# Splitting the transpose handshake into row and column halves, with row-0 degree sums and tail-row loads rearranged

A Trainium2 kernel in raw Bass, reviewed for correctness before it was run.

## The reference

~~~python
import numpy as np
import jax
import jax.numpy as jnp
def _softmax(x, axis=-1):
    return jax.nn.softmax(x, axis=axis)
def _gelu(x):
    return jax.nn.gelu(x, approximate=True)
def _silu(x):
    return jax.nn.silu(x)
def _sigmoid(x):
    return jax.nn.sigmoid(x)
def _layernorm(x, axis=-1, eps=1e-05):
    m = jnp.mean(x, axis=axis, keepdims=True)
    v = jnp.var(x, axis=axis, keepdims=True)
    return (x - m) / jnp.sqrt(v + eps)
def _scatter_add(tgt, idx, src, axis=0):
    return tgt.at[idx].add(src)
def _segment_sum(src, seg, n):
    return jax.ops.segment_sum(src, seg, n)
kernel_name = 'mk_adj_preln_d1_adj_r2_f6f162'
def setup_inputs(seed: int=0):
    np.random.seed(seed)
    _w = jnp.asarray
    def _rec_inputs():
        import jax
        import jax.numpy as jnp
        _gk = jax.random.key(seed)
        x = 7.22e-05 + 1 * jax.random.normal(jax.random.fold_in(_gk, 1), (1354, 512), jnp.float32)
        _a = jax.random.bernoulli(jax.random.fold_in(_gk, 2), 0.00295421, (1354, 1354))
        _a = jnp.logical_or(_a, jnp.swapaxes(_a, -1, -2))
        _a = jnp.logical_or(_a, jnp.eye(1354, dtype=bool))
        _af = _a.astype(jnp.float32)
        _d = jnp.maximum(_af.sum(-1), 1.0) ** (-0.5)
        _af = _af * _d[..., :, None] * _d[..., None, :]
        adj = _af
        return (x, adj)
    x, adj = _rec_inputs()
    def _L0_gnn_setup():
        import jax, jax.numpy as jnp
        import numpy as np
        N = 4096
        D = 512
        def adjacent_mat(adj):
            adj = adj + jnp.eye(adj.shape[0], dtype=adj.dtype)
            deg = jnp.sum(adj, axis=1)
            dinv = jnp.where(deg > 0, deg ** (-0.5), 0.0).astype(adj.dtype)
            return dinv[:, None] * adj * dinv[None, :]
        key = jax.random.key(seed)
        k1, k2 = jax.random.split(key)
        x = jax.random.normal(k1, (N, D), dtype=jnp.float32)
        Coefficient2 = 1e-08 * jnp.ones((N, N), dtype=jnp.float32)
        A = jax.random.uniform(k2, (N, N), dtype=jnp.float32)
        return {'x': x, 'Coefficient2': Coefficient2, 'A': A}
    _L0_gnn_all = _L0_gnn_setup()
    _L0_gnn_in = {k: v for k, v in _L0_gnn_all.items() if k in ()}
    del _L0_gnn_all
    return {'x': x, 'adj': adj}
def reference(x, adj):
    import jax
    import jax.numpy as jnp
    def _L0_gnn_ref(x, Coefficient2, A):
        import jax, jax.numpy as jnp
        import numpy as np
        N = 4096
        D = 512
        def adjacent_mat(adj):
            adj = adj + jnp.eye(adj.shape[0], dtype=adj.dtype)
            deg = jnp.sum(adj, axis=1)
            dinv = jnp.where(deg > 0, deg ** (-0.5), 0.0).astype(adj.dtype)
            return dinv[:, None] * adj * dinv[None, :]
        A_c = jax.lax.stop_gradient(A)
        adj = adjacent_mat((A_c + A_c.T) * 0.5)
        y = Coefficient2 @ adj
        y = y @ x
        return y
    h = jnp.maximum(_layernorm(x, axis=-1), 0.0)
    x = x + _L0_gnn_ref(h, adj, adj)
    return x
_drawn_inputs = setup_inputs
def setup_inputs(seed=0):
    import zlib
    import numpy as np
    out = dict(_drawn_inputs(seed))
    spreads = {}
    factors = {}
    for name, (base, spread) in spreads.items():
        noise = np.random.default_rng([zlib.crc32(name.encode()), seed]).standard_normal(out[name].shape)
        drawn = base * np.exp(spread * noise) if base else spread * noise
        out[name] = jnp.asarray(drawn.astype(out[name].dtype))
    for name, factor in factors.items():
        out[name] = (out[name] * factor).astype(out[name].dtype)
    return out
~~~

## The kernel before

This version passed the check below.

~~~python
import concourse.bass as bass
from concourse import mybir
from contextlib import ExitStack
WARM_UP = 0
CFG = ([0, 2, 2] + [1] * 8, 1, 2, 3)
def graph_layer(nc: bass.Bass, x: bass.AP, A: bass.AP, out: bass.AP):
    f32 = mybir.dt.float32
    f32r = mybir.dt.float32r
    ALU = mybir.AluOpType
    ACT = mybir.ActivationFunctionType
    AX = mybir.AxisListType
    P = 128
    N, D = x.shape
    NB = -(-N // P)
    TAIL = N - (NB - 1) * P
    T64 = 64
    LO = 6
    HALVES = ((0, LO), (LO, NB))
    NHI = NB - LO
    NSEQ = NHI + NB
    SLOTS = 4
    EPS = 1e-5
    ACT_G, DVE_A, DVE_B, DVE_C = CFG
    TINY = 1.1754943508222875e-38
    SECOND = [*range(LO, NB - 2), NB - 1, NB - 2]
    TAIL_AT = SECOND.index(NB - 1)
    def size(i):
        return TAIL if i == NB - 1 else P
    def end(i):
        return min(i * P, N)
    CUTS = ((0, 4), (4, 6), (6, 9), (9, NB))
    GROUPS = [[(max(a, n), b) for a, b in CUTS if b > n] for n in range(NB)]
    FIRST = [sum(len(g) for g in GROUPS[:n]) for n in range(NB + 1)]
    below = [max(a, n + 1) < b for n in range(NB) for a, b in GROUPS[n]]
    BELOW = [sum(below[:q]) for q in range(len(below) + 1)]
    LOW = [FIRST[n] + sum(b <= LO for a, b in GROUPS[n]) for n in range(NB)]
    PARTS = [1 + FIRST[n + 1] - LOW[n] + (n > LO) for n in range(NB)]
    EARLY = FIRST[2]
    PLACES = {4: (0, 5, 10, 15), 3: (0, 6, 12), 2: (0, 6), 1: (0,)}
    LATE = (8, 11, 14, 17)
    DUP = P - TAIL
    MIX = 3 * TAIL - P
    X, Y = NB - 1, NB
    def chunk(s, half):
        return NB - 1 if s == half == 0 else NB + 2 * s + half
    def step_chunk(k):
        return k if k < NB - 1 else NB
    ctx = ExitStack()
    with ctx:
        def sb(name, shape, dt):
            return ctx.enter_context(nc.sbuf_tensor(name, shape, dt))
        def sem(name):
            return ctx.enter_context(nc.semaphore(name))
        def next_offset():
            return -(-nc.sbuf_base // 32) * 32
        def at(name, shape, dt, offset):
            return nc.alloc_sbuf_tensor_at(name, shape, dt, offset=offset)
        z_at = next_offset()
        sb("zone_z", [P, NB * 2 * D], f32)
        g_at = next_offset()
        sb("zone_g", [P, NB * 2 * D], f32)
        lo_bytes = (NB + 1) * LO * P * 4
        A_lo = at("A_lo", [P, NB + 1, LO * P], f32, z_at)
        x_in = at("x_in", [P, 2, D], f32, z_at + lo_bytes)
        xr = at("xr", [P, 2, D], f32, z_at + lo_bytes + 2 * D * 4)
        z = at("z", [P, NB, 2, D], f32r, z_at)
        g = at("g", [P, NB, 2, D], f32r, g_at)
        x_res = at("x_res", [P, NB, D], f32, g_at)
        y_out = at("y_out", [P, NB, D], f32, g_at + NB * D * 4)
        A_hi = sb("A_hi", [P, NB + 1, N - LO * P], f32)
        AT = sb("AT", [P, NB + 1, N], f32)
        ring = sb("ring", [P, SLOTS, 2, LO * P], f32r)
        rest_tail = sb("rest_tail", [P, D], f32r)
        minus_rests = sb("minus_rests", [P, 1], f32)
        ident = sb("ident", [P, P], f32)
        neg_half = sb("neg_half", [P, 2], f32)
        stats = sb("stats", [P, NB, 6], f32)
        moments = sb("moments", [P, NB, 2], f32)
        sums = sb("sums", [P, NB, 4], f32)
        degree = sb("degree", [P, NB], f32)
        positive = sb("positive", [P, NB], f32)
        base = sb("base", [P, NB, 2], f32)
        power = sb("power", [P, NB, 2], f32)
        g_scale = sb("g_scale", [P, NB], f32)
        z_scale = sb("z_scale", [P, NB], f32)
        bank = [ctx.enter_context(nc.psum_tensor(f"bank{b}", [P, D], f32)) for b in range(8)]
        load_lo = [sem(f"load_lo{n}") for n in range(LO)]
        load_hi = [sem(f"load_hi{n}") for n in range(NB - 1)]
        x_done = [sem(f"x_done{n}") for n in range(NB)]
        res_done = sem("res_done")
        tail_lo_done = sem("tail_lo_done")
        tail_hi_done = sem("tail_hi_done")
        tail_at_done = sem("tail_at_done")
        tail_g_done = sem("tail_g_done")
        tail_z_done = sem("tail_z_done")
        minus_ones = sem("minus_ones")
        minus_ready = sem("minus_ready")
        out_done = sem("out_done")
        ident_zero = sem("ident_zero")
        ident_ready = sem("ident_ready")
        exponent_ready = sem("exponent_ready")
        transposed = sem("transposed")
        row_stored = sem("row_stored")
        at_stored = sem("at_stored")
        eye_added = sem("eye_added")
        c_added = sem("c_added")
        r_added = sem("r_added")
        heads = sem("heads")
        rests = sem("rests")
        chunk_used = sem("chunk_used")
        sums_ready = sem("sums_ready")
        stats_ready = sem("stats_ready")
        moments_ready = sem("moments_ready")
        var_ready = sem("var_ready")
        xr_ready = sem("xr_ready")
        degree_ready = sem("degree_ready")
        base_ready = sem("base_ready")
        power_ready = sem("power_ready")
        scale_ready = sem("scale_ready")
        g_head = sem("g_head")
        g_ready = sem("g_ready")
        z_scale_ready = sem("z_scale_ready")
        z_head = sem("z_head")
        drained = sem("drained")
        def S_blocks(rows, i0, i1):
            if i1 <= LO:
                return A_lo[:, rows, i0 * P:end(i1)]
            return A_hi[:, rows, i0 * P - LO * P:end(i1) - LO * P]
        def slots_of(s):
            return [chunk(s, half) % SLOTS for half in range(2)]
        def column(s):
            i = SECOND[s] if s < NHI else s - NHI
            cols = size(i)
            if s < NHI:
                return (lambda ks, r: A_hi[0:r, ks, (i - LO) * P:(i - LO) * P + cols]), cols
            return (lambda ks, r: AT[0:r, ks, i * P:i * P + cols]), cols
        LAST_IN = [max(q for q in range(EARLY) if (q + 3) % 4 == pair) for pair in range(LO // 2)]
        def group_banks(q):
            pair = 3 if q >= EARLY else (q + 3) % 4
            return bank[2 * pair], bank[2 * pair + 1]
        steps = [(n, j, FIRST[n] + j, a, b) for n in range(NB) for j, (a, b) in enumerate(GROUPS[n])]
        NQ = len(steps)
        def groups_of(n):
            return [s for s in steps if s[0] == n]
        full = (NB - 1) * P
        TAIL_PARTS = ((0, T64), (T64, TAIL))
        def row_block(n, i0, i1):
            return S_blocks(n, i0, i1), A[n * P:(n + 1) * P, i0 * P:end(i1)]
        def column_block(n, i0, i1):
            return (S_blocks(slice(i0, i1), n, n + 1),
                    A[i0 * P:i1 * P, n * P:(n + 1) * P].rearrange("(k p) c -> p k c", p=P))
        def tail_rows(i0, i1):
            return [(S_blocks(NB - 1, i0, i1)[p0:p1], A[full + p0:full + p1, i0 * P:end(i1)])
                    for p0, p1 in TAIL_PARTS]
        def loads_lo(n):
            found = [row_block(n, n, LO)]
            if n + 1 < LO:
                found.append(column_block(n, n + 1, LO))
            return found
        def loads_hi(n):
            found = [row_block(n, max(n, LO), NB)]
            if n + 1 < NB - 1:
                found.append(column_block(n, max(n + 1, LO), NB - 1))
            if n == 0:
                found += tail_rows(0, 1)
            if n == 1:
                found += tail_rows(1, LO) + tail_rows(LO, NB)
            return found
        block = ctx.enter_context(nc.Block())
        @block.sync
        def _(sp):
            for n in range(NB - 1):
                if n < LO:
                    for dst, src in loads_lo(n):
                        sp.dma_start(dst, src).then_inc(load_lo[n], 16)
                if n < 2:
                    sp.dma_start(x_in[:, n, :], x[n * P:(n + 1) * P, :]).then_inc(x_done[n], 16)
                for dst, src in loads_hi(n):
                    sp.dma_start(dst, src).then_inc(load_hi[n], 16)
            def repeat_tail(t, done):
                for dst, block, src in ((slice(TAIL, P), X, slice(0, DUP)), (slice(0, T64), Y, slice(0, T64)),
                                        (slice(T64, TAIL), Y, slice(T64, TAIL)),
                                        (slice(TAIL, MIX), Y, slice(DUP, TAIL))):
                    sp.dma_start(t[dst, block, :], t[src, X, :]).then_inc(done, 16)
            sp.wait_ge(r_added, BELOW[FIRST[LO]])
            repeat_tail(A_lo, tail_lo_done)
            sp.wait_ge(c_added, NQ)
            sp.wait_ge(r_added, BELOW[NQ])
            sp.wait_ge(sums_ready, NB - 1 - LO)
            repeat_tail(A_hi, tail_hi_done)
            sp.wait_ge(g_ready, NB)
            sp.dma_start(g[TAIL:P, NB - 1, 0, :].bitcast(f32),
                         rest_tail[0:DUP, :].bitcast(f32)).then_inc(tail_g_done, 16)
            sp.dma_start(g[TAIL:MIX, NB - 1, 1, :].bitcast(f32),
                         rest_tail[DUP:TAIL, :].bitcast(f32)).then_inc(tail_g_done, 16)
            sp.wait_ge(row_stored, NQ)
            sp.wait_ge(at_stored, BELOW[NQ])
            repeat_tail(AT, tail_at_done)
            sp.wait_ge(drained, TAIL_AT + 1)
            sp.dma_start(z[TAIL:P, NB - 1, 0, :].bitcast(f32),
                         rest_tail[0:DUP, :].bitcast(f32)).then_inc(tail_z_done, 16)
            sp.dma_start(z[TAIL:MIX, NB - 1, 1, :].bitcast(f32),
                         rest_tail[DUP:TAIL, :].bitcast(f32)).then_inc(tail_z_done, 16)
            sp.wait_ge(chunk_used, chunk(NHI, 0))
            sp.dma_start(x_res[:, 0:NB - 1, :], x[0:full, :].rearrange("(k p) d -> p k d", p=P)
                         ).then_inc(res_done, 16)
            for p0, p1 in TAIL_PARTS:
                sp.dma_start(x_res[p0:p1, NB - 1, :], x[full + p0:full + p1, :]).then_inc(res_done, 16)
            with sp.Fori(0, NB - 1) as m:
                sp.wait_ge(drained, NHI + 1 + m)
                sp.dma_start(out[bass.ds(m * P, P), :], y_out[:, bass.ds(m, 1), :].rearrange("p o d -> p (o d)")
                             ).then_inc(out_done, 16)
            sp.wait_ge(drained, NSEQ)
            for p0, p1 in TAIL_PARTS:
                sp.dma_start(out[full + p0:full + p1, :], y_out[p0:p1, NB - 1, :]).then_inc(out_done, 16)
            sp.wait_ge(out_done, (NB + 1) * 16)
        @block.gpsimd
        def _(pool):
            nc.gpsimd.memset(ident[:], 0.0).then_inc(ident_zero, 1)
            nc.gpsimd.memset(neg_half[:], -0.5).then_inc(exponent_ready, 1)
            pool.wait_ge(ident_zero, 1)
            nc.gpsimd.affine_select(out=ident[:], in_=ident[:], compare_op=ALU.not_equal, fill=1.0, base=0,
                                    pattern=[[-1, P]], channel_multiplier=1).then_inc(ident_ready, 1)
            nc.gpsimd.memset(minus_rests[:], -1.0).then_inc(minus_ones, 1)
            pool.wait_ge(minus_ones, 1)
            nc.gpsimd.affine_select(out=minus_rests[:], in_=minus_rests[:], compare_op=ALU.is_gt, fill=0.0,
                                    base=TAIL, pattern=[[0, 1]], channel_multiplier=-1).then_inc(minus_ready, 1)
            pool.wait_ge(exponent_ready, 1)
            def add_columns(n, groups):
                for _, _, q, a, b in groups:
                    a = max(a, n + 1)
                    if a >= b:
                        continue
                    pool.wait_ge(at_stored, BELOW[q + 1])
                    parts = []
                    if b > a and min(b, NB - 1) > a:
                        parts.append((P, slice(a, min(b, NB - 1))))
                    if b == NB:
                        parts.append((TAIL, slice(NB - 1, NB)))
                    for r, ks in parts:
                        blocks = S_blocks(ks, n, n + 1)[0:r]
                        last = nc.gpsimd.tensor_tensor(blocks, blocks, AT[0:r, ks, n * P:(n + 1) * P], ALU.add)
                    last.then_inc(r_added, 1)
            def powers(n):
                r = size(n)
                pool.wait_ge(var_ready, n + 1)
                pool.wait_ge(base_ready, n + 1)
                nc.gpsimd.tensor_tensor(power[0:r, n, :], base[0:r, n, :], neg_half[0:r, :],
                                        ALU.pow).then_inc(power_ready, 1)
            add_columns(0, groups_of(0)[:2])
            powers(0)
            add_columns(0, groups_of(0)[2:])
            add_columns(1, groups_of(1))
            for n in range(1, NB):
                powers(n)
                if n + 1 < NB:
                    add_columns(n + 1, groups_of(n + 1))
        @block.scalar
        def _(act):
            def store_group(n, _, q, a, b):
                act.wait_ge(transposed, q + 1)
                row_bank, col_bank = group_banks(q)
                nc.scalar.copy(AT[0:size(n), n, a * P:end(b)],
                               row_bank[0:size(n), 0:end(b) - a * P]).then_inc(row_stored, 1)
                a2, full_end = max(a, n + 1), min(b, NB - 1)
                if a2 < b:
                    blocks = col_bank[:, :].rearrange("p (k c) -> p k c", c=P)
                    if full_end > a2:
                        last = nc.scalar.copy(AT[:, a2:full_end, n * P:(n + 1) * P],
                                              blocks[:, a2 - a:full_end - a, :])
                    if b == NB:
                        last = nc.scalar.copy(AT[0:TAIL, NB - 1, n * P:(n + 1) * P], blocks[0:TAIL, NB - 1 - a, :])
                    last.then_inc(at_stored, 1)
            def head_lo(n):
                r, c = P, step_chunk(n)
                act.wait_ge(c_added, LOW[n])
                if n > 0:
                    act.wait_ge(r_added, BELOW[FIRST[n]])
                if n == NB - 1:
                    act.wait_ge(tail_lo_done, 64)
                if c >= SLOTS:
                    act.wait_ge(chunk_used, c - SLOTS + 1)
                nc.scalar.activation(ring[0:r, c % SLOTS, 0, :], A_lo[0:r, n, :], ACT.Copy,
                                     accum_out=sums[0:r, n, 0:1]).then_inc(heads, 1)
            def sum_below(n):
                r, w = size(n), (n - LO) * P
                nc.scalar.activation(A_hi[0:r, n, 0:w], A_hi[0:r, n, 0:w], ACT.Copy,
                                     accum_out=sums[0:r, n, PARTS[n] - 1:PARTS[n]]).then_inc(sums_ready, 1)
            def head_g(n):
                r = size(n)
                act.wait_ge(scale_ready, n + 1)
                for part in (0,) if n < NB - 1 else (0, 1):
                    nc.scalar.activation(g[0:r, n, part, :], xr[0:r, n % 2, :], ACT.Copy,
                                         scale=g_scale[0:r, n:n + 1]).then_inc(g_head, 1)
                if n + 2 < NB:
                    for p0, p1 in ((0, P),) if n + 2 < NB - 1 else TAIL_PARTS:
                        act.dma_start(x_in[p0:p1, n % 2, :], x[(n + 2) * P + p0:(n + 2) * P + p1, :]
                                      ).then_inc(x_done[n + 2], 16)
            for group in groups_of(0):
                if group[3] == LO:
                    head_lo(0)
                store_group(*group)
            others = groups_of(1)[2:]
            for group in groups_of(1)[:2]:
                store_group(*group)
            head_g(0)
            for group in others:
                store_group(*group)
            def head_half(c, slot, half, source, cols):
                k0, k1 = HALVES[half]
                act.wait_ge(chunk_used, c - SLOTS + 1)
                v = ring[:, slot, 0, 0:(k1 - k0) * P].rearrange("p (k c) -> p k c", c=P)
                nc.scalar.copy(v[:, :, 0:cols], source(slice(k0, k1), P)).then_inc(heads, 1)
            def head_of(s, halves=(0, 1)):
                for half in halves:
                    head_half(chunk(s, half), slots_of(s)[half], half, *column(s))
            for n in range(1, NB):
                if n == NB - 1:
                    head_of(0, (0,))
                head_lo(n)
                if n > LO:
                    sum_below(n)
                todo = groups_of(n + 1) if n + 1 < NB else []
                for group in todo[:ACT_G[n]]:
                    store_group(*group)
                head_g(n)
                for group in todo[ACT_G[n]:]:
                    store_group(*group)
            act.wait_ge(sums_ready, NB - 1 - LO)
            act.wait_ge(tail_hi_done, 64)
            head_of(0, (1,))
            head_of(1)
            def z_evac(i, src):
                r = size(i)
                for part in (0,) if i < NB - 1 else (0, 1):
                    nc.scalar.activation(z[0:r, i, part, :], src[0:r, :], ACT.Copy,
                                         scale=z_scale[0:r, i:i + 1]).then_inc(z_head, 1)
            act.wait_ge(chunk_used, NB + 1)
            act.wait_ge(rests, NB + 1)
            act.wait_ge(g_ready, NB)
            act.wait_ge(z_scale_ready, 1)
            for i in range(LO):
                z_evac(i, bank[i])
            for s in range(2, 2 + NHI):
                if s == NHI:
                    act.wait_ge(tail_at_done, 64)
                head_of(s)
                act.wait_ge(chunk_used, chunk(s - 2, 2))
                z_evac(SECOND[s - 2], bank[6 + (s - 2) % 2])
            with act.Fori(0, (NSEQ - 1 - (2 + NHI)) // 2) as it:
                for odd in range(2):
                    s0 = 2 + NHI + odd
                    for half in range(2):
                        head_half(chunk(s0, half) + 4 * it, slots_of(s0)[half], half,
                                  lambda ks, r: AT[0:r, ks, bass.ds((s0 - NHI + 2 * it) * P, P)], P)
            head_of(NSEQ - 1)
        @block.vector
        def _(dve):
            def statistics(n):
                r = size(n)
                dve.wait_ge(x_done[n], 16 if n < NB - 1 else 32)
                nc.vector.bn_stats(stats[0:r, n, :], x_in[0:r, n % 2, :]).then_inc(stats_ready, 1)
            def mean_and_variance(n):
                r = size(n)
                dve.wait_ge(stats_ready, n + 1)
                nc.vector.bn_aggr(moments[0:r, n, :], stats[0:r, n, :]).then_inc(moments_ready, 1)
            def centre(n):
                r = size(n)
                dve.wait_ge(moments_ready, n + 1)
                nc.vector.tensor_scalar(base[0:r, n, 0:1], moments[0:r, n, 1:2], EPS, None,
                                        ALU.add).then_inc(var_ready, 1)
                nc.vector.tensor_scalar(xr[0:r, n % 2, :], x_in[0:r, n % 2, :], moments[0:r, n, 0:1], 0.0,
                                        ALU.subtract, ALU.max).then_inc(xr_ready, 1)
            def add_group(n, _, q, a, b):
                r = size(n)
                dve.wait_ge(row_stored, q + 1)
                if a == n:
                    diag = S_blocks(n, n, n + 1)[0:r]
                    nc.vector.scalar_tensor_tensor(out=diag, in0=ident[0:r, 0:r], scalar=2.0, in1=diag,
                                                   op0=ALU.mult, op1=ALU.add).then_inc(eye_added, 1)
                    dve.wait_ge(eye_added, n + 1)
                blocks = S_blocks(n, a, b)[0:r]
                if b <= LO:
                    last = nc.vector.tensor_tensor(blocks, blocks, AT[0:r, n, a * P:end(b)], ALU.add)
                else:
                    part = 1 + q - LOW[n]
                    last = nc.vector.scalar_tensor_tensor(out=blocks, in0=blocks, scalar=1.0,
                                                          in1=AT[0:r, n, a * P:end(b)], op0=ALU.mult, op1=ALU.add,
                                                          accum_out=sums[0:r, n, part:part + 1])
                last.then_inc(c_added, 1)
            def degrees(n):
                r = size(n)
                dve.wait_ge(heads, step_chunk(n) + 1)
                dve.wait_ge(c_added, FIRST[n + 1])
                if n > LO:
                    dve.wait_ge(sums_ready, n - LO)
                nc.vector.reduce_sum(degree[0:r, n:n + 1], sums[0:r, n, 0:PARTS[n]], AX.X).then_inc(degree_ready, 1)
                dve.wait_ge(degree_ready, n + 1)
                nc.vector.tensor_scalar(positive[0:r, n:n + 1], degree[0:r, n:n + 1], 0.0, None, ALU.is_gt)
                nc.vector.tensor_scalar(base[0:r, n, 1:2], degree[0:r, n:n + 1], 0.5, TINY,
                                        ALU.mult, ALU.max).then_inc(base_ready, 1)
            def mixed_tail(dst, head, source):
                return nc.vector.scalar_tensor_tensor(out=dst, in0=head, scalar=minus_rests[0:MIX, :], in1=source,
                                                      op0=ALU.mult, op1=ALU.add)
            def rest_lo(n):
                c = step_chunk(n)
                dve.wait_ge(heads, c + 1)
                if n < NB - 1:
                    nc.vector.tensor_tensor(ring[:, c % SLOTS, 1, :], A_lo[:, n, :],
                                            ring[:, c % SLOTS, 0, :].bitcast(f32), ALU.subtract).then_inc(rests, 1)
                else:
                    mixed_tail(ring[0:MIX, c % SLOTS, 1, :], ring[0:MIX, c % SLOTS, 0, :].bitcast(f32),
                               A_lo[0:MIX, Y, :]).then_inc(rests, 1)
            def scale_g(n):
                r = size(n)
                dve.wait_ge(power_ready, n + 1)
                dve.wait_ge(base_ready, n + 1)
                nc.vector.tensor_scalar(g_scale[0:r, n:n + 1], power[0:r, n, 1:2], positive[0:r, n:n + 1],
                                        power[0:r, n, 0:1], ALU.mult, ALU.mult).then_inc(scale_ready, 1)
            def rest_g(n):
                r = size(n)
                dve.wait_ge(g_head, n + 1)
                dst = g[0:r, n, 1, :] if n < NB - 1 else rest_tail[0:TAIL, :]
                nc.vector.scalar_tensor_tensor(out=dst, in0=xr[0:r, n % 2, :],
                                               scalar=g_scale[0:r, n:n + 1], in1=g[0:r, n, 0, :].bitcast(f32),
                                               op0=ALU.mult, op1=ALU.subtract).then_inc(g_ready, 1)
            def rest_half(c, slot, half, source, cols):
                k0, k1 = HALVES[half]
                dve.wait_ge(heads, c + 1)
                v = ring[:, slot, :, 0:(k1 - k0) * P].rearrange("p t (k c) -> p t k c", c=P)
                kf = min(k1, NB - 1)
                last = nc.vector.tensor_tensor(v[:, 1, 0:kf - k0, 0:cols], source(slice(k0, kf), P),
                                               v[:, 0, 0:kf - k0, 0:cols].bitcast(f32), ALU.subtract)
                if k1 == NB:
                    last = mixed_tail(v[0:MIX, 1, kf - k0, 0:cols], v[0:MIX, 0, kf - k0, 0:cols].bitcast(f32),
                                      source(Y, MIX))
                last.then_inc(rests, 1)
            def rest_of(s, halves=(0, 1)):
                for half in halves:
                    rest_half(chunk(s, half), slots_of(s)[half], half, *column(s))
            dve.wait_ge(ident_ready, 1)
            dve.wait_ge(minus_ready, 1)
            todo = groups_of(0)
            for group in todo[:2]:
                add_group(*group)
            statistics(0)
            mean_and_variance(0)
            centre(0)
            for group in todo[2:]:
                add_group(*group)
            degrees(0)
            rest_lo(0)
            scale_g(0)
            rest_g(0)
            todo = groups_of(1)
            for group in todo:
                add_group(*group)
            statistics(1)
            mean_and_variance(1)
            centre(1)
            for n in range(1, NB):
                if n == NB - 1:
                    rest_of(0, (0,))
                degrees(n)
                rest_lo(n)
                scale_g(n)
                todo = groups_of(n + 1) if n + 1 < NB else []
                for group in todo[:DVE_A]:
                    add_group(*group)
                rest_g(n)
                if n + 1 < NB:
                    for group in todo[DVE_A:DVE_B]:
                        add_group(*group)
                    statistics(n + 1)
                    for group in todo[DVE_B:DVE_C]:
                        add_group(*group)
                    mean_and_variance(n + 1)
                    for group in todo[DVE_C:]:
                        add_group(*group)
                    centre(n + 1)
            nc.vector.scalar_tensor_tensor(out=z_scale[:, 0:NB - 1], in0=power[:, 0:NB - 1, 1], scalar=0.5,
                                           in1=positive[:, 0:NB - 1], op0=ALU.mult, op1=ALU.mult)
            nc.vector.scalar_tensor_tensor(out=z_scale[0:TAIL, NB - 1:], in0=power[0:TAIL, NB - 1:, 1], scalar=0.5,
                                           in1=positive[0:TAIL, NB - 1:], op0=ALU.mult,
                                           op1=ALU.mult).then_inc(z_scale_ready, 1)
            def z_rest(i, src, so_far):
                r = size(i)
                dst = z[0:r, i, 1, :]
                if i == NB - 1:
                    dve.wait_ge(tail_g_done, 32)
                    dst = rest_tail[0:r, :]
                dve.wait_ge(z_head, so_far)
                last = nc.vector.scalar_tensor_tensor(out=dst, in0=src[0:r, :],
                                                      scalar=z_scale[0:r, i:i + 1],
                                                      in1=z[0:r, i, 0, :].bitcast(f32),
                                                      op0=ALU.mult, op1=ALU.subtract)
                return last
            rest_of(0, (1,))
            rest_of(1)
            for i in range(LO):
                z_rest(i, bank[i], i + 1)
            for s in range(2, 2 + NHI):
                rest_of(s)
                z_rest(SECOND[s - 2], bank[6 + (s - 2) % 2],
                       LO + s - 1 + (s - 2 >= TAIL_AT)).then_inc(drained, 1)
            dve.wait_ge(res_done, 48)
            def result(m, slot, r=P):
                dst = y_out[0:r, bass.ds(m, 1), :].rearrange("p o d -> p (o d)")
                res = x_res[0:r, bass.ds(m, 1), :].rearrange("p o d -> p (o d)")
                nc.vector.tensor_tensor(dst, bank[slot][0:r, :], res,
                                        ALU.add).then_inc(drained, 1)
            with dve.Fori(0, (NSEQ - 1 - (2 + NHI)) // 2) as it:
                for odd in range(2):
                    s0 = 2 + NHI + odd
                    for half in range(2):
                        rest_half(chunk(s0, half) + 4 * it, slots_of(s0)[half], half,
                                  lambda ks, r: AT[0:r, ks, bass.ds((s0 - NHI + 2 * it) * P, P)], P)
                    dve.wait_ge(chunk_used, chunk(s0 - 2, 2) + 4 * it)
                    result(odd + 2 * it, 6 + (s0 - 2) % 2)
            rest_of(NSEQ - 1)
            for s in range(NSEQ - 3, NSEQ):
                dve.wait_ge(chunk_used, chunk(s, 2))
                result(s - NHI, 6 + s % 2, size(s - NHI))
        @block.tensor
        def _(pe):
            def groups_stored(q):
                pe.wait_ge(row_stored, q)
                pe.wait_ge(at_stored, BELOW[q])
            def transpose_group(n, _, q, a, b):
                if q < EARLY:
                    if q >= 4:
                        groups_stored(q - 3)
                else:
                    groups_stored(q)
                if b <= LO:
                    pe.wait_ge(load_lo[n], 16 * len(loads_lo(n)))
                elif n < NB - 1:
                    pe.wait_ge(load_hi[n], 16 * len(loads_hi(n)))
                row_bank, col_bank = group_banks(q)
                r = size(n)
                for i in range(a, b):
                    o = (i - a) * P
                    last = nc.tensor.transpose(row_bank[0:r, o:o + size(i)], S_blocks(i, n, n + 1)[0:size(i)],
                                               ident[0:size(i), 0:size(i)])
                    if i > n:
                        last = nc.tensor.transpose(col_bank[0:size(i), o:o + r], S_blocks(n, i, i + 1)[0:r],
                                                   ident[0:r, 0:r])
                last.then_inc(transposed, 1)
            def product(dst, slot, b, m, rhs, r, parts, first, final):
                stationary = ring[0:r, slot, parts[0], b * P:b * P + m]
                return nc.tensor.matmul(dst, stationary, rhs[0:r, parts[1], :], start=first, stop=final)
            pe.wait_ge(ident_ready, 1)
            for _ in range(WARM_UP):
                nc.tensor.matmul(bank[0][:, 0:P], ident[:], ident[:], start=True, stop=True)
            for n in (0, 1):
                for group in groups_of(n):
                    transpose_group(*group)
            def step(k):
                c = step_chunk(k)
                todo = dict(zip(LATE if k == 0 else PLACES[len(groups_of(k + 2))], groups_of(k + 2))
                            ) if k + 2 < NB else {}
                if k == 0:
                    order = [(i, *parts) for parts in ((0, 0), (1, 0), (0, 1)) for i in range(LO)]
                    pe.wait_ge(heads, 1)
                    pe.wait_ge(g_head, 1)
                elif k < NB - 1:
                    order = [(i, *parts) for i in range(LO) for parts in ((0, 0), (0, 1), (1, 0))]
                    pe.wait_ge(rests, c + 1)
                    pe.wait_ge(g_ready, k + 1)
                else:
                    order = [(i, *parts) for i in range(LO) for parts in ((0, 0), (1, 1))]
                    pe.wait_ge(rests, c + 1)
                    pe.wait_ge(g_head, NB + 1)
                    pe.wait_ge(tail_g_done, 32)
                seen = [0] * LO
                for at_product, (i, part, g_part) in enumerate(order):
                    if k == 0 and at_product == LO:
                        pe.wait_ge(rests, 1)
                    if k == 0 and at_product == 2 * LO:
                        pe.wait_ge(g_ready, 1)
                    if at_product < LO and k == 0:
                        groups_stored(LAST_IN[i // 2] + 1)
                    rows = MIX if k == NB - 1 and part == 1 else P
                    last = product(bank[i][:, :], c % SLOTS, i, P, g[:, k], rows, (part, g_part),
                                   k == 0 and seen[i] == 0, k == NB - 1 and seen[i] == 1)
                    seen[i] += 1
                    if at_product == len(order) - 1:
                        last.then_inc(chunk_used, 1)
                    if at_product in todo:
                        transpose_group(*todo[at_product])
            def output_half(c, slot, half, acc, m, operand):
                pe.wait_ge(rests, c + 1)
                for k in range(*HALVES[half]):
                    if k < NB - 1:
                        if operand is z and k == NB - 2:
                            pe.wait_ge(drained, NHI)
                        for parts in ((0, 0), (0, 1), (1, 0)):
                            last = product(bank[acc][0:m, :], slot, k - HALVES[half][0], m, operand[:, k], P,
                                           parts, k == 0 and parts == (0, 0), False)
                    else:
                        if operand is z:
                            pe.wait_ge(tail_z_done, 32)
                        for parts, rows in (((0, 0), P), ((1, 1), MIX)):
                            last = product(bank[acc][0:m, :], slot, k - HALVES[half][0], m, operand[:, k], rows,
                                           parts, False, parts == (1, 1))
                last.then_inc(chunk_used, 1)
            for k in range(NB - 1):
                step(k)
            groups_stored(NQ)
            for s in range(NHI):
                for half in range(2):
                    if s >= 2 and half == 0:
                        pe.wait_ge(drained, s - 1)
                    output_half(chunk(s, half), slots_of(s)[half], half, 6 + s % 2, size(SECOND[s]), g)
                    if s == half == 0:
                        step(NB - 1)
            pe.wait_ge(drained, NHI - 1)
            with pe.Fori(0, (NB - 1) // 2) as it:
                for odd in range(2):
                    s0 = NHI + odd
                    pe.wait_ge(drained, s0 - 1 + 2 * it)
                    for half in range(2):
                        output_half(chunk(s0, half) + 4 * it, slots_of(s0)[half], half, 6 + s0 % 2, P, z)
            pe.wait_ge(drained, NSEQ - 2)
            for half in range(2):
                output_half(chunk(NSEQ - 1, half), slots_of(NSEQ - 1)[half], half, 6 + (NSEQ - 1) % 2, TAIL, z)
def kernel(x, adj):
    import numpy as np
    import concourse.bacc as bacc
    from concourse.bass_utils import run_bass_kernel_spmd
    nc = bacc.Bacc("TRN2", target_bir_lowering=False, num_devices=1)
    arrays, args = {}, []
    for name, a in (("x", x), ("adj", adj)):
        a = np.ascontiguousarray(a)
        arrays[f"in_{name}_dram"] = a
        args.append(nc.dram_tensor(f"in_{name}_dram", a.shape, mybir.dt.from_np(a.dtype), kind="ExternalInput").ap())
    shape = arrays["in_x_dram"].shape
    args.append(nc.dram_tensor("out_dram", shape, mybir.dt.float32, kind="ExternalOutput").ap())
    graph_layer(nc, *args)
    r = run_bass_kernel_spmd(nc, [arrays], core_ids=[0])
    return r.results[0]["out_dram"]
~~~

## The change

The change lets the scalar engine evacuate the row half of a transposed group while the tensor engine is still producing the column half. It replaces the single `transposed` semaphore with `row_transposed` and `col_transposed`, and splits the bank-reuse waits the same way. For row 0, the degree's partial sums now come from the vector engine's adds, so `degrees(0)` no longer waits for the first head and `head_lo(0)` can run after the row stores. The tail rows are loaded in different portions, so most of them arrive with `load_hi[2]` instead of delaying `load_hi[1]`.

~~~diff
--- before.py
+++ after.py
@@ -33,9 +33,9 @@
     FIRST = [sum(len(g) for g in GROUPS[:n]) for n in range(NB + 1)]
     below = [max(a, n + 1) < b for n in range(NB) for a, b in GROUPS[n]]
     BELOW = [sum(below[:q]) for q in range(len(below) + 1)]
     LOW = [FIRST[n] + sum(b <= LO for a, b in GROUPS[n]) for n in range(NB)]
-    PARTS = [1 + FIRST[n + 1] - LOW[n] + (n > LO) for n in range(NB)]
+    PARTS = [len(GROUPS[0])] + [1 + FIRST[n + 1] - LOW[n] + (n > LO) for n in range(1, NB)]
     EARLY = FIRST[2]
     PLACES = {4: (0, 5, 10, 15), 3: (0, 6, 12), 2: (0, 6), 1: (0,)}
     LATE = (8, 11, 14, 17)
     DUP = P - TAIL
@@ -98,9 +98,10 @@
         out_done = sem("out_done")
         ident_zero = sem("ident_zero")
         ident_ready = sem("ident_ready")
         exponent_ready = sem("exponent_ready")
-        transposed = sem("transposed")
+        row_transposed = sem("row_transposed")
+        col_transposed = sem("col_transposed")
         row_stored = sem("row_stored")
         at_stored = sem("at_stored")
         eye_added = sem("eye_added")
         c_added = sem("c_added")
@@ -161,11 +162,11 @@
             found = [row_block(n, max(n, LO), NB)]
             if n + 1 < NB - 1:
                 found.append(column_block(n, max(n + 1, LO), NB - 1))
             if n == 0:
-                found += tail_rows(0, 1)
-            if n == 1:
-                found += tail_rows(1, LO) + tail_rows(LO, NB)
+                found += tail_rows(0, 2)
+            if n == 2:
+                found += tail_rows(2, LO) + tail_rows(LO, NB)
             return found
         block = ctx.enter_context(nc.Block())
         @block.sync
         def _(sp):
@@ -256,22 +257,27 @@
                 if n + 1 < NB:
                     add_columns(n + 1, groups_of(n + 1))
         @block.scalar
         def _(act):
-            def store_group(n, _, q, a, b):
-                act.wait_ge(transposed, q + 1)
-                row_bank, col_bank = group_banks(q)
+            def store_row(n, _, q, a, b):
+                act.wait_ge(row_transposed, q + 1)
                 nc.scalar.copy(AT[0:size(n), n, a * P:end(b)],
-                               row_bank[0:size(n), 0:end(b) - a * P]).then_inc(row_stored, 1)
+                               group_banks(q)[0][0:size(n), 0:end(b) - a * P]).then_inc(row_stored, 1)
+            def store_column(n, _, q, a, b):
                 a2, full_end = max(a, n + 1), min(b, NB - 1)
-                if a2 < b:
-                    blocks = col_bank[:, :].rearrange("p (k c) -> p k c", c=P)
-                    if full_end > a2:
-                        last = nc.scalar.copy(AT[:, a2:full_end, n * P:(n + 1) * P],
-                                              blocks[:, a2 - a:full_end - a, :])
-                    if b == NB:
-                        last = nc.scalar.copy(AT[0:TAIL, NB - 1, n * P:(n + 1) * P], blocks[0:TAIL, NB - 1 - a, :])
-                    last.then_inc(at_stored, 1)
+                if a2 >= b:
+                    return
+                act.wait_ge(col_transposed, BELOW[q + 1])
+                blocks = group_banks(q)[1][:, :].rearrange("p (k c) -> p k c", c=P)
+                if full_end > a2:
+                    last = nc.scalar.copy(AT[:, a2:full_end, n * P:(n + 1) * P],
+                                          blocks[:, a2 - a:full_end - a, :])
+                if b == NB:
+                    last = nc.scalar.copy(AT[0:TAIL, NB - 1, n * P:(n + 1) * P], blocks[0:TAIL, NB - 1 - a, :])
+                last.then_inc(at_stored, 1)
+            def store_group(*group):
+                store_row(*group)
+                store_column(*group)
             def head_lo(n):
                 r, c = P, step_chunk(n)
                 act.wait_ge(c_added, LOW[n])
                 if n > 0:
@@ -280,9 +286,9 @@
                     act.wait_ge(tail_lo_done, 64)
                 if c >= SLOTS:
                     act.wait_ge(chunk_used, c - SLOTS + 1)
                 nc.scalar.activation(ring[0:r, c % SLOTS, 0, :], A_lo[0:r, n, :], ACT.Copy,
-                                     accum_out=sums[0:r, n, 0:1]).then_inc(heads, 1)
+                                     accum_out=sums[0:r, n, 0:1] if n > 0 else None).then_inc(heads, 1)
             def sum_below(n):
                 r, w = size(n), (n - LO) * P
                 nc.scalar.activation(A_hi[0:r, n, 0:w], A_hi[0:r, n, 0:w], ACT.Copy,
                                      accum_out=sums[0:r, n, PARTS[n] - 1:PARTS[n]]).then_inc(sums_ready, 1)
@@ -295,12 +301,16 @@
                 if n + 2 < NB:
                     for p0, p1 in ((0, P),) if n + 2 < NB - 1 else TAIL_PARTS:
                         act.dma_start(x_in[p0:p1, n % 2, :], x[(n + 2) * P + p0:(n + 2) * P + p1, :]
                                       ).then_inc(x_done[n + 2], 16)
-            for group in groups_of(0):
-                if group[3] == LO:
-                    head_lo(0)
+            low, high = groups_of(0)[:2], groups_of(0)[2:]
+            for group in low:
                 store_group(*group)
+            for group in high:
+                store_row(*group)
+            head_lo(0)
+            for group in high:
+                store_column(*group)
             others = groups_of(1)[2:]
             for group in groups_of(1)[:2]:
                 store_group(*group)
             head_g(0)
@@ -379,19 +389,20 @@
                     nc.vector.scalar_tensor_tensor(out=diag, in0=ident[0:r, 0:r], scalar=2.0, in1=diag,
                                                    op0=ALU.mult, op1=ALU.add).then_inc(eye_added, 1)
                     dve.wait_ge(eye_added, n + 1)
                 blocks = S_blocks(n, a, b)[0:r]
-                if b <= LO:
+                if b <= LO and n > 0:
                     last = nc.vector.tensor_tensor(blocks, blocks, AT[0:r, n, a * P:end(b)], ALU.add)
                 else:
-                    part = 1 + q - LOW[n]
+                    part = 1 + q - LOW[n] if n > 0 else q
                     last = nc.vector.scalar_tensor_tensor(out=blocks, in0=blocks, scalar=1.0,
                                                           in1=AT[0:r, n, a * P:end(b)], op0=ALU.mult, op1=ALU.add,
                                                           accum_out=sums[0:r, n, part:part + 1])
                 last.then_inc(c_added, 1)
             def degrees(n):
                 r = size(n)
-                dve.wait_ge(heads, step_chunk(n) + 1)
+                if n > 0:
+                    dve.wait_ge(heads, step_chunk(n) + 1)
                 dve.wait_ge(c_added, FIRST[n + 1])
                 if n > LO:
                     dve.wait_ge(sums_ready, n - LO)
                 nc.vector.reduce_sum(degree[0:r, n:n + 1], sums[0:r, n, 0:PARTS[n]], AX.X).then_inc(degree_ready, 1)
@@ -526,13 +537,11 @@
             def groups_stored(q):
                 pe.wait_ge(row_stored, q)
                 pe.wait_ge(at_stored, BELOW[q])
             def transpose_group(n, _, q, a, b):
-                if q < EARLY:
-                    if q >= 4:
-                        groups_stored(q - 3)
-                else:
-                    groups_stored(q)
+                before = q if q >= EARLY else q - 3
+                if before > 0:
+                    pe.wait_ge(row_stored, before)
                 if b <= LO:
                     pe.wait_ge(load_lo[n], 16 * len(loads_lo(n)))
                 elif n < NB - 1:
                     pe.wait_ge(load_hi[n], 16 * len(loads_hi(n)))
@@ -541,12 +550,17 @@
                 for i in range(a, b):
                     o = (i - a) * P
                     last = nc.tensor.transpose(row_bank[0:r, o:o + size(i)], S_blocks(i, n, n + 1)[0:size(i)],
                                                ident[0:size(i), 0:size(i)])
-                    if i > n:
+                last.then_inc(row_transposed, 1)
+                if max(a, n + 1) < b:
+                    if before > 0:
+                        pe.wait_ge(at_stored, BELOW[before])
+                    for i in range(max(a, n + 1), b):
+                        o = (i - a) * P
                         last = nc.tensor.transpose(col_bank[0:size(i), o:o + r], S_blocks(n, i, i + 1)[0:r],
                                                    ident[0:r, 0:r])
-                last.then_inc(transposed, 1)
+                    last.then_inc(col_transposed, 1)
             def product(dst, slot, b, m, rhs, r, parts, first, final):
                 stationary = ring[0:r, slot, parts[0], b * P:b * P + m]
                 return nc.tensor.matmul(dst, stationary, rhs[0:r, parts[1], :], start=first, stop=final)
             pe.wait_ge(ident_ready, 1)
~~~

## The check

The check is the build for the chip, then a run in the instruction-level simulator with its race detector on. The run must end, and the outputs must be finite and agree with the reference within bounds. The ways it can end:

A. it passes
B. a data race: two accesses to the same memory (SBUF, PSUM or DRAM) that nothing orders, a PSUM bank conflict among them
C. a semaphore race: a wait that different increments can meet, or an increment or clear that is not ordered with a wait and can change what the wait sees
D. deadlock or hang: instructions wait on each other for ever, whether the build finds the cycle, the simulator stops, or the run times out
E. NaN or inf turns up in an output or on the way
F. wrong values: finite, but they differ from the reference by more than the check allows
G. a read of memory that was never written or still holds another tile's data, or an access out of bounds
H. the build refuses the kernel: no space, an operand or instruction that the hardware rules do not allow, or a check of the builder such as low-precision accumulation
I. the chip stops the program with an error

## The review, before the run

Constants: NB=11, TAIL=74, LO=6, FIRST=[0,4,8,12,16,19,22,24,26,28,29,30], NQ=30, EARLY=8, BELOW[30]=26.

**In-place update of S against the transposes (least trusted).** A group (n, a, b) has two sets of PE reads.
- Row transposes read `S_blocks(i, n, n + 1)`, which is column n.
- Column transposes read `S_blocks(n, i, i + 1)` for i > n, which is row n.

Two engines later add into those bytes in place.
- Pool `add_columns` writes column n after `at_stored >= BELOW[q + 1]`. That follows `store_column`, which follows `col_transposed`, which follows both sets of transposes on PE. This is safe.
- DVE `add_group` writes `S_blocks(n, a, b)`, row n, after only `dve.wait_ge(row_stored, q + 1)`.

Before the change, `row_stored` followed `transposed`, and `transposed` was raised after the last transpose of both kinds. That chain protected the column transposes' reads.

Now `store_row` waits on `row_transposed`, raised by `last.then_inc(row_transposed, 1)` before the column loop starts. So `row_stored` reaching q+1 says nothing about the column reads of group q.

Take q=0. PE finishes four row transposes and raises `row_transposed` to 1. It then reads A_lo[:, 0, 128:512] for three column transposes. Meanwhile ACT copies the row bank and raises `row_stored` to 1. DVE adds the diagonal, then rewrites A_lo[:, 0, 0:512]. DVE has otherwise waited only on `ident_ready`, `minus_ready` and its own `eye_added`. No chain joins the PE reads to the DVE write.

Some later groups are ordered by accident. The second group of row 2 is added after `rest_g(1)`, whose `g_head` follows that group's `store_column` on ACT. The first group of row 2 (q=8) is added before `rest_g`, with no such cover. For q>=8 the column transposes can also be held back by `pe.wait_ge(at_stored, BELOW[before])`, which widens the window. If DVE won, AT would hold transposed sums instead of transposed A. Timing may often hide this, but nothing orders it.

**PSUM banks.** Row and column halves use different banks of a pair. Reuse of the row bank waits for `row_stored >= before`, and reuse of the column bank waits for `at_stored >= BELOW[before]`. For q=4..7, before=q-3 names the previous user of the pair. For q>=8 it is the immediately preceding group. `step(0)` still uses `groups_stored` before products take banks 0–5. Safe.

**Semaphore counts.** `row_transposed` rises once per group, 30 in all. `col_transposed` rises only when `max(a, n + 1) < b`, 26 in all, matching BELOW. Diagonal-only groups (q=12, 19, 26, 29) return early in `store_column`. One semaphore is added.

**Deadlock.** ACT's new row-0 order is groups 0 and 1, rows 2 and 3, `head_lo(0)`, then columns 2 and 3. `head_lo(0)` needs `c_added` 2, which needs from ACT only `row_stored` 2. PE's column half of q=6 needs `at_stored` 3, which follows `head_lo(0)`. No cycle.

**Row-0 sums.** `PARTS[0]` is 4 and `sums` has 4 columns. Parts q=0..3 are all written by `accum_out`, and `degrees(0)` waits `c_added` 4. The diagonal is added before the accumulation, so the degree is unchanged. `head_lo(0)` passes no accumulator, so nothing overwrites part 0. Safe.

**Tail loads.** `load_hi[0]` has 4 DMAs and brings tail columns 0–1, covering n=0 and n=1 because PE has already waited on it. `load_hi[2]` has 6 and brings the rest before n=2's group (9,11). The waits use `len(loads_hi(n))`, so counts agree. Safe.

**Shapes and hardware rules.** The row-0 `scalar_tensor_tensor` has the form already used for the high groups, with equal start partitions. Numerics change only in summation order.

A: 7%
B: 87%
C: 1%
D: 1%
E: 0.5%
F: 2%
G: 0.5%
H: 0.5%
I: 0.5%

Forecast: B.

## The result

The version failed with a data race.

~~~text
RaceCondition: Single-core race (core 0)
WRITE(A_lo_49) without proper synchronization with prior op READ(A_lo_49) which is PE instruction #5, but this WRITE is only synchronized with PE instructions through #4.
Prior Instruction I-1053 :  PE Matmult out=[dt.float32@bank7_set+128:[[512, 128], [1, 128]]] in=[dt.float32@ident_set:[[128, 128], [1, 128]], dt.float32@A_lo_49_set+128:[[9216, 128], [1, 128]]] start_tensor_calc=True stop_tensor_calc=True is_transpose=True tile_size=(128, 128) tile_position=(0, 0) 
Current Instruction I-576 : DVE TensorScalarPtr wait:S[eye_added]>=1 out=[dt.float32@A_lo_49_set:[[9216, 128], [1, 512]], dt.float32@sums_set:[[44, 128], [1, 1]]] in=[dt.float32@A_lo_49_set:[[9216, 128], [1, 512]], 1, dt.float32@AT_set:[[16248, 128], [1, 512]]] op0=AluOpType.mult reverse0=False op1=AluOpType.add reverse1=False apply_transpose=False is_tensor_scalar_addr=False is_scalar_tensor_tensor=True is_tensor_tensor_scan=False negate_second_output=False  update:S[c_added]++1
~~~

## The repair

A later version passed the same check. Against the failing version:

~~~diff
--- before.py
+++ after.py
@@ -384,6 +384,7 @@
             def add_group(n, _, q, a, b):
                 r = size(n)
                 dve.wait_ge(row_stored, q + 1)
+                dve.wait_ge(col_transposed, BELOW[q + 1])
                 if a == n:
                     diag = S_blocks(n, n, n + 1)[0:r]
                     nc.vector.scalar_tensor_tensor(out=diag, in0=ident[0:r, 0:r], scalar=2.0, in1=diag,
~~~

## Why

**The fault.** The column transposes of group q read row n of S. The DVE overwrites that row in place, and the change removed the chain that had ordered the two for every group.

In `transpose_group`, the PE now raises `last.then_inc(row_transposed, 1)` after the row transposes. Only then does it issue the column transposes, which read `S_blocks(n, i, i + 1)[0:r]`. The scalar engine's `store_row` waits on `act.wait_ge(row_transposed, q + 1)` and raises `row_stored`. In `add_group` the DVE's only wait on another engine before it writes `S_blocks(n, a, b)` is still `dve.wait_ge(row_stored, q + 1)`.

Before the change, `row_stored` implied `transposed`, which the PE raised after the last transpose of either kind. One wait therefore covered both sets of reads. After the change the same wait covers, of group q's two sets, only the row transposes.

**How the message comes about.** It is group q=0, with n=0, a=0, b=4. `WARM_UP` is 0, so the first four PE matmuls are the row transposes for i = 0 to 3. The fifth is the column transpose for i=1.

- It reads `S_blocks(0, 1, 2)`, which is A_lo at offset 128 of block 0.
- `group_banks(0)` gives pair (0 + 3) % 4 = 3, so `col_bank` is bank 7, and o = 128.
- The tool prints `bank7_set+128` and `A_lo_49_set+128` for PE instruction #5.

The current instruction is the DVE add. It writes 512 elements from the start of A_lo, with its accumulator at the start of `sums`, which is n=0 and part 0. Its printed wait on `eye_added` is the DVE's own diagonal step. The chain behind it is `row_stored` 1, the scalar copy, `row_transposed` 1, the fourth row transpose. That is the tool's "only synchronized with PE instructions through #4". The write covers columns 0 to 511, and the unordered read covers 128 to 255.

**The repair.** It is one line in `add_group`: `dve.wait_ge(col_transposed, BELOW[q + 1])`. `col_transposed` rises once per group that has column transposes, at the last of them. `BELOW[q + 1]` counts those groups from 0 to q, so for q=0 the DVE waits for 1. The wait holds back the diagonal write and the add until the PE has finished the column reads of group q.

A diagonal-only group has no column reads, and there the count simply equals the previous one. This is a cure: the new wait names the event that ends the conflicting reads. The scalar engine keeps its early row evacuation, and only the DVE gains a wait.

**What has nothing to do with it.** The later version passed with that line as its only difference. The tail-load split, the row-0 sums, the reordered `head_lo(0)` and the PSUM bank waits are therefore sound under this check. Moving row 0's low groups to `scalar_tensor_tensor` explains the opcode in the message. By the code, the earlier `tensor_tensor` would have written the same bytes of `A_lo`.

**Not settled.** The tool reports one pair. Reading the code, other groups such as q=8 lack the order too, but no report shows them. Nor does the run show whether the write ever overtook the read, or what values would have come out.

## On a chip

Yes, if the timing went the wrong way: the Trainium skill's "Trainium Architecture — The Big Picture" says engines run in parallel and synchronize only through semaphores, and no semaphore joins these two accesses. By the code, a DVE write that came first would put already-summed blocks into AT, and Pool would add them into S again, giving finite wrong values without an error. How often the DVE would win on a chip is not shown.

## The review in hindsight

The review was right in letter and in place. The deciding step was to list both sets of PE reads, then both engines that add into those bytes, and ask of each which semaphore ends which reads. That led to "`row_stored` reaching q+1 says nothing about the column reads of group q", and to the q=0 example that the tool then reported with the same operands.

It also separated the safe writer from the unsafe one. Pool's `add_columns` goes through `at_stored`, hence `col_transposed`. The DVE's `add_group` waits on other engines only through `row_stored`. Its remark that timing may often hide the fault is not tested by the run. The areas it closed as safe stayed unchanged in the version that passed. No real flaw shows.

## What to carry to other kernels

When one completion semaphore is split in two, list every wait that used the old one, directly or through a chain, and ask which reads and writes it was protecting. A wait that names one buffer, here the stored row of AT, may also have been guarding the source operand of other instructions. For an in-place update, find the last read of the old bytes on every engine and check that the writer waits on a semaphore raised by the completion of that read, or by something ordered after that completion, or, for a read on the writer's own engine, that an explicit drain comes between.
